# A change to a kernel

A Trainium2 kernel in Tile for eight cores. Each change is traced through the code before it is run; then its result is given, and at the end why.

## The inputs

From the reference program:

~~~python
kernel_name = 'mk_adaln_d1_jaxref_r8_d9799a'
~~~

The reference program's inputs, by name, type and shape, before any split over the cores:

~~~text
L0_attn_x: bfloat16 [8, 512, 128]
L0_attn_Wq: bfloat16 [128, 1024]
L0_attn_Wk: bfloat16 [128, 1024]
L0_attn_Wv: bfloat16 [128, 1024]
L0_attn_Wo: bfloat16 [1024, 128]
L0_attn_rel_emb: bfloat16 [32, 16]
L0_ffn_gate_w: bfloat16 [2, 128]
L0_ffn_w1: bfloat16 [2, 128, 512]
L0_ffn_b1: bfloat16 [2, 512]
L0_ffn_w2: bfloat16 [2, 512, 128]
L0_ffn_b2: bfloat16 [2, 128]
L0_ffn_sw1: bfloat16 [128, 512]
L0_ffn_sb1: bfloat16 [512]
L0_ffn_sw2: bfloat16 [512, 128]
L0_ffn_sb2: bfloat16 [128]
L0_c: bfloat16 [8, 128]
L0_wmod: bfloat16 [128, 768]
~~~

## The kernel

This version passes the check below.

~~~python
import numpy as np
import ml_dtypes
from concourse import mybir
import concourse.bass as bass
from concourse.kernels.custom_comms.mesh import tile_mesh_allgather_device
BF = mybir.dt.bfloat16
HF = mybir.dt.float16
F32 = mybir.dt.float32
AF = mybir.ActivationFunctionType
ALU = mybir.AluOpType
AX = mybir.AxisListType
BUCKET_STARTS = [0, 1, 2, 3, 4, 5, 6, 7, 8, 12, 16, 23, 32, 46, 64, 91]
ALPHA = 3.5
def input_shard_spec():
    b = ("core_a", "core_b", "hbm")
    return {"L0_attn_x": (b, None, None), "L0_c": (b, None)}
def _bucket(d):
    n = -d
    base = 16 if n < 0 else 0
    n = abs(n)
    return base + sum(1 for s in BUCKET_STARTS[1:] if n >= s)
def kernel(tc, ins, outs):
    nc = tc.nc
    x_d, c_d = ins["L0_attn_x"], ins["L0_c"]
    out_d = outs[0]
    groups = [list(range(8))]
    E = mybir.EngineType
    oh = np.zeros((32, 512 + 128), np.float32)
    for i in range(511):
        oh[_bucket(255 - i), i] += 1.0
        oh[15, i] -= 1.0
    oh[31, 512:] += 1.0
    oh[15, 512:] -= 1.0
    oh_d = nc.inline_tensor(oh.astype(ml_dtypes.bfloat16), name="oh_tab")
    eye = np.eye(128, dtype=np.float32)
    idh_d = nc.inline_tensor(eye.astype(np.float16), name="idh_tab")
    idb_d = nc.inline_tensor(np.concatenate([eye[::-1], eye], 1).astype(ml_dtypes.bfloat16), name="idb_tab")
    with tc.sbuf_pool(name="const", bufs=1) as cp, tc.sbuf_pool(name="work", bufs=2) as wp, \
            tc.psum_pool(name="ps", bufs=1) as ps, tc.manual_schedule(engines={E.PE, E.Activation, E.DVE}):
        def mm(out, lhsT, rhs, start, stop, **kw):
            return nc.tensor.matmul(out, lhsT, rhs, start=start, stop=stop, **kw)
        def misc(shape, dtype=F32):
            return ps.tile(shape, dtype, name="m", tag="m", bufs=2)
        def big(shape=(128, 1024), dtype=F32):
            return ps.tile(list(shape), dtype, name="S", tag="S", bufs=3)
        wsrc = cp.tile([128, 512], BF, name="wsrc")
        nc.vector.memset(wsrc[:], 0.0)
        epsc = cp.tile([128, 1], F32, name="epsc")
        nc.vector.memset(epsc[:], 1e-5)
        nc.scalar.preload_act_table_set("natural_log_exp_and_others")
        x = cp.tile([128, 2, 2, 128], BF, name="x")
        nc.sync.dma_start(out=x[:], in_=x_d[0].rearrange("(h p b) d -> p h b d", p=128, b=2))
        rel = cp.tile([32, 16], BF, name="rel")
        nc.scalar.dma_start(out=rel[:], in_=ins["L0_attn_rel_emb"][:, :])
        oht = cp.tile([32, 640], BF, name="oht")
        nc.sync.dma_start(out=oht[:], in_=oh_d[:, :])
        ccol = cp.tile([128, 1], BF, name="ccol")
        nc.gpsimd.dma_start(out=ccol[:], in_=c_d.rearrange("o d -> d o"))
        idh = cp.tile([128, 128], HF, name="idh")
        nc.sync.dma_start(out=idh[:], in_=idh_d[:, :])
        wmod = cp.tile([128, 6, 128], BF, name="wmod")
        wk = cp.tile([128, 1024], BF, name="wk")
        wq = cp.tile([128, 1024], BF, name="wq")
        wv = cp.tile([128, 1024], BF, name="wv")
        nc.scalar.dma_start(out=wmod[:], in_=ins["L0_wmod"].rearrange("k (s d) -> k s d", s=6))
        nc.sync.dma_start(out=wk[:], in_=ins["L0_attn_Wk"][:, :])
        nc.sync.dma_start(out=wq[:], in_=ins["L0_attn_Wq"][:, :])
        idb = cp.tile([128, 256], BF, name="idb")
        nc.sync.dma_start(out=idb[:], in_=idb_d[:, :])
        flip = idb[:, 0:128]
        nc.sync.dma_start(out=wv[:], in_=ins["L0_attn_Wv"][:, :])
        rows = cp.tile([14, 128], BF, name="rows")
        nc.gpsimd.dma_start(out=rows[0:8, :], in_=ins["L0_ffn_b1"].rearrange("e (c p) -> (e c) p", p=128))
        nc.gpsimd.dma_start(out=rows[8:12, :], in_=ins["L0_ffn_sb1"].rearrange("(c p) -> c p", p=128))
        nc.gpsimd.dma_start(out=rows[12:14, :], in_=ins["L0_ffn_gate_w"][:, :])
        ones = cp.tile([128, 128], BF, name="ones")
        nc.gpsimd.memset(ones[:], 1.0)
        v = cp.tile([128, 4, 16, 65], HF, name="v")
        nc.gpsimd.memset(v[:, :, :, 64:65], 1.0)
        tiny = cp.tile([128, 1], F32, name="tiny")
        nc.gpsimd.memset(tiny[:], 1e-30)
        wps = big()
        def warm(n):
            for _ in range(n):
                mm(wps[:, 0:512], wsrc[:, 0:128], wsrc[:], True, True)
        warm(5)
        L_p = misc([16, 512])
        mm(L_p[:, 0:511], rel[:], oht[:, 0:511], True, True)
        L = cp.tile([16, 512], BF, name="L")
        nc.scalar.copy(L[:, 0:511], L_p[:, 0:511])
        T = [cp.tile([128, 2, 346], BF, name=f"T{p}") for p in range(8)]
        def load_T(p, eng):
            eng.dma_start(out=T[p][:], in_=bass.AP(L_dram, 2 * p * 512, [[1, 128], [512, 2], [1, 346]]))
        L_dram = nc.dram_tensor("L_dram", [16, 512], BF)
        nc.sync.dma_start(out=L_dram[:, 0:511], in_=L[:, 0:511])
        en = cp.tile([128, 1], F32, name="en")
        nc.scalar.activation(en[:], ccol[:], AF.Exp, scale=-1.0)
        def ln_stats(blocks, tag):
            n = len(blocks)
            st = wp.tile([128, n, 6], F32, name="st" + tag)
            mv = wp.tile([128, n, 2], F32, name="mv" + tag)
            for i, b in enumerate(blocks):
                nc.vector.bn_stats(st[:, i, :], b)
            for i, b in enumerate(blocks):
                nc.vector.bn_aggr(mv[:, i, :], st[:, i, :])
            return mv
        def ln_rstd(mv, n, tag):
            lv = wp.tile([128, n, 1], F32, name="lv" + tag)
            nc.scalar.activation(lv[:], mv[:, :, 1:2], AF.Ln, bias=epsc[:])
            rs = wp.tile([128, n, 1], F32, name="rs" + tag)
            nc.scalar.activation(rs[:], lv[:], AF.Exp, scale=-0.5)
            return rs
        mv = ln_stats([x[:, b // 2, b % 2, :] for b in range(4)], "1")
        rs = ln_rstd(mv, 4, "1")
        nc.vector.tensor_scalar(en[:], en[:], 1.0, None, ALU.add)
        sg = cp.tile([128, 1], F32, name="sg")
        nc.vector.reciprocal(sg[:], en[:])
        shl = cp.tile([128, 2], BF, name="shl")
        nc.vector.tensor_tensor(shl[:, 0:1], sg[:], ccol[:], ALU.mult)
        nc.vector.scalar_tensor_tensor(shl[:, 1:2], ccol[:], sg[:], shl[:, 0:1], ALU.mult, ALU.subtract)
        modc_p = misc([128, 4])
        for j, sl in enumerate((1, 4, 0, 3)):
            for t in range(2):
                mm(modc_p[:, j:j + 1], wmod[:, sl, :], shl[:, t:t + 1], t == 0, t == 1)
        warm(1)
        xn = cp.tile([128, 4, 128], HF, name="xn")
        for b in range(4):
            nc.vector.tensor_scalar(xn[:, b, :], x[:, b // 2, b % 2, :], mv[:, b, 0:1], rs[:, b, :], ALU.subtract, ALU.mult)
        modc = cp.tile([128, 4], F32, name="modc")
        nc.vector.tensor_scalar(modc[:, 0:2], modc_p[:, 0:2], 1.0, None, ALU.add)
        nc.vector.tensor_copy(modc[:, 2:4], modc_p[:, 2:4])
        ca1, cb1, sa, sb = (modc[:, j:j + 1] for j in range(4))
        sq = cp.tile([128, 2, 8, 8], F32, name="sq")
        for i, w in enumerate((wk, wq)):
            nc.scalar.activation(sq[:, i], w[:].rearrange("k (p s f) -> k p s f", p=8, f=16)[:, :, :, 0], AF.Square)
        sqr = cp.tile([128, 16], BF, name="sqr")
        load_T(0, nc.sync)
        wo = cp.tile([128, 8, 128], BF, name="wo")
        w1 = cp.tile([128, 3, 512], BF, name="w1")
        w2 = cp.tile([128, 12, 128], BF, name="w2")
        b2 = cp.tile([1, 3, 128], BF, name="b2")
        load_T(1, nc.sync)
        load_T(2, nc.sync)
        nc.sync.dma_start(out=wo[:], in_=ins["L0_attn_Wo"].rearrange("(c p) d -> p c d", p=128))
        for p in range(3, 8):
            load_T(p, nc.sync)
        nc.sync.dma_start(out=w1[:, 0:2, :], in_=ins["L0_ffn_w1"].rearrange("e d h -> d e h"))
        nc.sync.dma_start(out=w1[:, 2, :], in_=ins["L0_ffn_sw1"][:, :])
        nc.sync.dma_start(out=w2[:, 0:8, :], in_=ins["L0_ffn_w2"].rearrange("e (c p) d -> p (e c) d", p=128))
        nc.sync.dma_start(out=w2[:, 8:12, :], in_=ins["L0_ffn_sw2"].rearrange("(c p) d -> p c d", p=128))
        nc.sync.dma_start(out=b2[:, 0:2, :], in_=ins["L0_ffn_b2"].rearrange("(o e) d -> o e d", o=1))
        nc.sync.dma_start(out=b2[:, 2, :], in_=ins["L0_ffn_sb2"].rearrange("(o d) -> o d", o=1))
        hT_p = misc([128, 4, 128], HF)
        for b in range(4):
            nc.tensor.transpose(hT_p[:, b, :], xn[:, b, :], idh[:])
        hT = cp.tile([128, 512], HF, name="hT")
        for h in range(2):
            nc.vector.tensor_scalar(hT[:, h * 256:(h + 1) * 256].rearrange("k (p b) -> k b p", b=2), hT_p[:, 2 * h:2 * h + 2, :],
                                    ca1, sa, ALU.mult, ALU.add)
        QT = [[None, None] for _ in range(8)]
        KT = [None] * 8
        def proj_k(p, split=False):
            t = misc([128, 512])
            mm(t[:], wk[:, p * 128:(p + 1) * 128], hT[:], True, True)
            KT[p] = cp.tile([128, 512], HF, name=f"KT{p}")
            if split:
                nc.vector.tensor_copy(KT[p][:, 0:256], t[:, 0:256])
                nc.vector.tensor_copy(KT[p][:, 256:512], t[:, 256:512])
            else:
                nc.vector.tensor_copy(KT[p][:], t[:])
        def proj_q(p, hf, copy=None):
            t = misc([128, 256])
            mm(t[:], wq[:, p * 128:(p + 1) * 128], hT[:, hf * 256:hf * 256 + 256], True, True)
            QT[p][hf] = cp.tile([128, 256], HF, name=f"QT{p}_{hf}")
            (copy or nc.vector.tensor_copy)(QT[p][hf][:], t[:])
        def proj_v(b, i, copy=None):
            t = misc([128, 512])
            mm(t[:], hT[:, b * 128:(b + 1) * 128], wv[:, i * 512:(i + 1) * 512], True, True)
            (copy or nc.vector.tensor_copy)(v[:, b, i * 8:(i + 1) * 8, 0:64], t[:].rearrange("k (h d) -> k h d", d=64))
        ed = cp.tile([128, 16, 1], F32, name="ed")
        vp = cp.tile([128, 2, 16, 65], HF, name="vp")
        R = cp.tile([128, 2, 8, 4], F32, name="R")
        nshift = cp.tile([128, 8], F32, name="nshift")
        BAND = [{}, {}]
        for hf in range(2):
            for kb in range(4):
                lo = max(hf * 256, (kb - 1) * 128)
                hi = min(hf * 256 + 256, kb * 128 + 218)
                if hi > lo:
                    BAND[hf][kb] = (lo - hf * 256, lo - kb * 128 + 128, hi - lo)
        ctxn = [cp.tile([128, 2, 1024], HF, name=f"ctxn{h}") for h in range(2)]
        NS = 16
        St, Pt = {}, {}
        def scores(s, j):
            hf, p = divmod(s, 8)
            S = St[s, j] = big()
            for i in range(2):
                kb = 2 * j + i
                for h in range(2):
                    r = slice(64 * h, 64 * h + 64)
                    mm(S[:, h * 512 + i * 256:h * 512 + i * 256 + 256], KT[p][r, kb * 128:(kb + 1) * 128], QT[p][hf][r, :],
                       i == 0, False, tile_position=(64 * h, 0), skip_group_check=True)
        def bias(s, j):
            hf, p = divmod(s, 8)
            S = St[s, j]
            for h in range(2):
                for i in range(2):
                    kb = 2 * j + i
                    if kb in BAND[hf]:
                        q0, t0, w = BAND[hf][kb]
                        o = h * 512 + i * 256 + q0
                        mm(S[:, o:o + w], flip, T[p][:, h, t0:t0 + w], False, True, skip_group_check=True)
        def expo(s, j):
            P = Pt[s, j] = wp.tile([128, 2, 2, 256], BF, name="P", tag="P", bufs=8)
            nc.scalar.activation(P[:].rearrange("k a b q -> k (a b q)"), St.pop((s, j))[:], AF.Exp, bias=nshift[:, s % 8:s % 8 + 1])
        def ctx(s):
            hf, p = divmod(s, 8)
            C = misc([128, 4, 65])
            Ps = [Pt.pop((s, 0)), Pt.pop((s, 1))]
            for qb in range(2):
                for h in range(2):
                    for kb in range(4):
                        vt = vp[:, kb - 2] if (kb > 2 * hf + qb + 1) else v[:, kb]
                        mm(C[:, qb * 2 + h, :], Ps[kb // 2][:, h, kb % 2, qb * 128:(qb + 1) * 128], vt[:, 2 * p + h, :],
                           kb == 0, kb == 3)
            nc.vector.reciprocal(R[:, hf, p, :], C[:, :, 64])
            nc.vector.tensor_tensor(
                ctxn[hf][:, :, p * 128:(p + 1) * 128].rearrange("k q (h d) -> k q h d", h=2),
                C[:, :, 0:64].rearrange("k (q h) d -> k q h d", q=2),
                R[:, hf, p, :].rearrange("k (q h o) -> k q h o", q=2, o=1).to_broadcast([128, 2, 2, 64]), ALU.mult)
        K = {}
        def late_consts():
            rT_p = misc([128, 14], BF)
            nc.tensor.transpose(rT_p[:], rows[:], idb[0:14, 128:142])
            rT = K["rT"] = cp.tile([128, 14], F32, name="rT")
            nc.vector.tensor_copy(rT[:], rT_p[:])
            rep = cp.tile([128, 2, 128], BF, name="rep")
            for t in range(2):
                nc.gpsimd.tensor_copy(rep[:, t, :], shl[:, t:t + 1].to_broadcast([128, 128]))
            g_p = misc([128, 2, 128])
            for s in range(2):
                for t in range(2):
                    mm(g_p[:, s, :], rep[:, t, :], wmod[:, 2 + 3 * s, :], t == 0, t == 1)
            graw = cp.tile([128, 256], F32, name="graw")
            nc.vector.tensor_copy(graw[:], g_p[:].rearrange("k a d -> k (a d)"))
            gs = cp.tile([128, 256], F32, name="gs")
            ga = cp.tile([128, 256], F32, name="ga")
            nc.gpsimd.tensor_scalar(gs[:], graw[:], 0.0, 2.0, ALU.is_ge, ALU.mult)
            nc.gpsimd.tensor_scalar(gs[:], gs[:], -1.0, None, ALU.add)
            nc.gpsimd.tensor_tensor(ga[:], gs[:], graw[:], ALU.mult)
            nc.gpsimd.tensor_scalar(ga[:], ga[:], 0.25, None, ALU.max)
            nc.gpsimd.tensor_tensor(ga[:], ga[:], gs[:], ALU.mult)
            wos = K["wos"] = cp.tile([128, 8, 128], BF, name="wos")
            nc.gpsimd.tensor_tensor(wos[:], wo[:], ga[:, 0:128].unsqueeze(1).to_broadcast([128, 8, 128]), ALU.mult)
            w2s = K["w2s"] = cp.tile([128, 12, 128], BF, name="w2s")
            nc.gpsimd.tensor_tensor(w2s[:], w2[:], ga[:, 128:256].unsqueeze(1).to_broadcast([128, 12, 128]), ALU.mult)
            bt = cp.tile([1, 128], F32, name="bt")
            nc.gpsimd.tensor_tensor(bt[:], b2[:, 0, :], b2[:, 1, :], ALU.add)
            nc.gpsimd.tensor_tensor(bt[:], bt[:], b2[:, 2, :], ALU.add)
            b2s = K["b2s"] = cp.tile([1, 128], BF, name="b2s")
            nc.gpsimd.tensor_tensor(b2s[:], bt[:], ga[0:1, 128:256], ALU.mult)
            g0r = K["g0r"] = cp.tile([128, 2, 128], BF, name="g0r")
            nc.gpsimd.tensor_copy(g0r[:, 0, :], rT[:, 12:13].to_broadcast([128, 128]))
            ng = cp.tile([128, 1], F32, name="ng")
            nc.gpsimd.tensor_scalar(ng[:], rT[:, 13:14], -1.0, None, ALU.mult)
            nc.gpsimd.tensor_copy(g0r[:, 1, :], ng[:].to_broadcast([128, 128]))
        ctxT = [cp.tile([128, 8, 256], HF, name=f"ctxT{h}") for h in range(2)]
        W = [{}, {}]
        def tr(hf, p0, n, copy=None):
            tp = misc([128, n, 256], HF)
            for i in range(n):
                for qb in range(2):
                    nc.tensor.transpose(tp[:, i, qb * 128:(qb + 1) * 128],
                                        ctxn[hf][:, qb, (p0 + i) * 128:(p0 + i + 1) * 128], idh[:])
            (copy or nc.vector.tensor_copy)(ctxT[hf][:, p0:p0 + n, :], tp[:])
        def attn_out(hf):
            w = W[hf]
            w["x1"] = wp.tile([128, 2, 128], F32, name="x1", tag="x1")
            o_p = misc([128, 2, 128])
            for b in range(2):
                for p in range(8):
                    mm(o_p[:, b, :], ctxT[hf][:, p, b::2], K["wos"][:, p, :], p == 0, p == 7)
            nc.vector.tensor_tensor(w["x1"][:], o_p[:], x[:, hf], ALU.add)
            w["mv"] = ln_stats([w["x1"][:, b, :] for b in range(2)], "2")
        def ln2_rstd(hf):
            W[hf]["rs"] = ln_rstd(W[hf]["mv"], 2, "2")
        def ln2(hf):
            w = W[hf]
            n2 = wp.tile([128, 2, 128], HF, name="n2", tag="n2")
            for b in range(2):
                nc.vector.tensor_scalar(n2[:, b, :], w["x1"][:, b, :], w["mv"][:, b, 0:1], w["rs"][:, b, :], ALU.subtract, ALU.mult)
            h2_p = misc([128, 256], HF)
            for b in range(2):
                nc.tensor.transpose(h2_p[:, b * 128:(b + 1) * 128], n2[:, b, :], idh[:])
            h2 = w["h2"] = wp.tile([128, 256], HF, name="h2", tag="h2")
            nc.vector.tensor_scalar(h2[:], h2_p[:], cb1, sb, ALU.mult, ALU.add)
            gd = misc([128, 256])
            for t in range(2):
                mm(gd[:], K["g0r"][:, t, :], h2[:], t == 0, t == 1)
            mk = w["mk"] = wp.tile([128, 2, 256], HF, name="mk", tag="mk")
            nc.vector.scalar_tensor_tensor(mk[:, 0, :], gd[:], 0.0, h2[:], ALU.is_ge, ALU.mult)
            nc.vector.tensor_tensor(mk[:, 1, :], h2[:], mk[:, 0, :], ALU.subtract)
            w["hid"] = wp.tile([128, 12, 256], BF, name="hid", tag="hid")
        def hidden(hf, k, hp, eng):
            w = W[hf]
            e, ch = divmod(k, 4)
            rhs = w["h2"][:] if e == 2 else w["mk"][:, e, :]
            mm(hp, w1[:, e, ch * 128:(ch + 1) * 128], rhs, True, True)
            rT = K["rT"]
            if eng is nc.scalar:
                nc.scalar.activation(w["hid"][:, k, :], hp, AF.Relu, bias=rT[:, k:k + 1])
            else:
                nc.vector.tensor_scalar(w["hid"][:, k, :], hp, rT[:, k:k + 1], 0.0, ALU.add, ALU.max)
        ORDER = [8, 9, 10, 11, 0, 1, 2, 3, 4, 5, 6, 7]
        def down(hf):
            w = W[hf]
            f_p = misc([128, 2, 128])
            for b in range(2):
                for n, k in enumerate(ORDER):
                    mm(f_p[:, b, :], w["hid"][:, k, b * 128:(b + 1) * 128], K["w2s"][:, k, :], n == 0, False)
                mm(f_p[:, b, :], ones[0:1, :], K["b2s"][:], False, True)
            w["fin"] = wp.tile([128, 258], BF, name="fin", tag="fin")
            nc.vector.tensor_tensor(w["fin"][:, 0:256].rearrange("k (b d) -> k b d", b=2), f_p[:], w["x1"][:], ALU.add)
            nc.gpsimd.tensor_copy(w["fin"][:, 256:258], K["badc"][:] if hf else ones[:, 0:2])
        def send(hf):
            every = wp.tile([128, 8, 258], BF, name="every", tag="every")
            tile_mesh_allgather_device(tc, every[:], W[hf]["fin"][:], "R p f -> S p R f", replica_groups=groups)
            nc.sync.dma_start(out=out_d[:, hf * 256:(hf + 1) * 256, :].rearrange("r (p b) d -> p r (b d)", b=2), in_=every[:, :, 0:256])
            return every
        def check_rows():
            mx = wp.tile([128, 2], F32, name="mx")
            nc.vector.tensor_reduce(mx[:, 0:1], R[:], AX.XYZ, ALU.max)
            nc.vector.tensor_reduce(mx[:, 1:2], R[:], AX.XYZ, ALU.min)
            bad = wp.tile([128, 2], BF, name="bad")
            nc.gpsimd.tensor_scalar(bad[:, 0:1], mx[:, 0:1], 1e30, None, ALU.is_gt)
            nc.gpsimd.tensor_scalar(bad[:, 1:2], mx[:, 1:2], 1e-30, None, ALU.is_lt)
            bad_p = misc([128, 2])
            mm(bad_p[:], ones[:], bad[:], True, True)
            badc = K["badc"] = cp.tile([128, 2], BF, name="badc")
            nc.vector.tensor_copy(badc[:], bad_p[:])
        def exact_attention():
            for h in range(16):
                p, r = h // 2, slice(64 * (h % 2), 64 * (h % 2) + 64)
                for q in range(4):
                    hf, qb = divmod(q, 2)
                    S = misc([128, 512])
                    band = [kb for kb in range(4) if abs(kb - q) <= 1]
                    mm(S[:], QT[p][hf][r, qb * 128:(qb + 1) * 128], KT[p][r, :], True, False, tile_position=(64 * (h % 2), 0), skip_group_check=True)
                    for kb in band:
                        t0 = (q - kb) * 128 + 128
                        w = min(128, 346 - t0)
                        mm(S[0:w, kb * 128:(kb + 1) * 128], T[p][:, h % 2, t0:t0 + w], flip, False, kb == band[-1], skip_group_check=True)
                    sb = wp.tile([128, 512], F32, name="xs", tag="xs")
                    far = min(512, (q + 2) * 128)
                    nc.vector.tensor_copy(sb[:, 0:far], S[:, 0:far])
                    if far < 512:
                        nc.vector.tensor_scalar(sb[:, far:512], S[:, far:512], dl[:, h:h + 1], None, ALU.add)
                    m = wp.tile([128, 3], F32, name="xm", tag="xm")
                    nc.vector.tensor_reduce(m[:, 0:1], sb[:], AX.X, ALU.max)
                    nc.vector.tensor_scalar(m[:, 1:2], m[:, 0:1], -1.0, None, ALU.mult)
                    Pq = wp.tile([128, 512], HF, name="xp", tag="xp")
                    nc.scalar.activation(Pq[:], sb[:], AF.Exp, bias=m[:, 1:2])
                    Pt_p = misc([128, 4, 128], HF)
                    for kb in range(4):
                        nc.tensor.transpose(Pt_p[:, kb, :], Pq[:, kb * 128:(kb + 1) * 128], idh[:])
                    Pk = wp.tile([128, 4, 128], HF, name="xk", tag="xk")
                    nc.vector.tensor_copy(Pk[:], Pt_p[:])
                    C = misc([128, 65])
                    for kb in range(4):
                        mm(C[:], Pk[:, kb, :], v[:, kb, h, :], kb == 0, kb == 3)
                    nc.vector.reciprocal(m[:, 2:3], C[:, 64:65])
                    nc.vector.tensor_scalar(ctxn[hf][:, qb, h * 64:(h + 1) * 64], C[:, 0:64], m[:, 2:3], None, ALU.mult)
        def fallback(every):
            cnt = wp.tile([1, 1], F32, name="cnt")
            nc.vector.tensor_reduce(cnt[:], every[0:1, :, 256:258], AX.XYZ, ALU.add)
            cnti = wp.tile([1, 1], mybir.dt.int32, name="cnti")
            nc.vector.tensor_copy(cnti[:], cnt[:])
            rv = nc.values_load(cnti[:], min_val=0, max_val=4096)
            with tc.If(rv > 0):
                exact_attention()
                for hf in range(2):
                    tr(hf, 0, 4)
                    tr(hf, 4, 4)
                    attn_out(hf)
                    ln2_rstd(hf)
                    ln2(hf)
                    for k in range(12):
                        hp = misc([128, 256])
                        hidden(hf, k, hp[:], nc.vector)
                    down(hf)
                    send(hf)
        proj_k(0, split=True)
        proj_q(0, 0, nc.scalar.copy)
        with nc.allow_low_precision(reason="a scale estimate only"):
            nc.vector.tensor_reduce(sqr[:].rearrange("k (a p) -> k a p", a=2), sq[:], AX.X, ALU.add)
        ss_p = misc([128, 32])
        mm(ss_p[:, 0:16], ones[:], sqr[:], True, True)
        mm(ss_p[:, 16:32], oht[:, 512:640], rel[:], True, True)
        scores(0, 0)
        lss = cp.tile([128, 16], F32, name="lss")
        nc.scalar.activation(lss[:], ss_p[:, 0:16], AF.Ln, bias=tiny[:])
        nc.scalar.activation(ed[:, :, 0], ss_p[:, 16:32], AF.Exp)
        dl = cp.tile([128, 16], F32, name="dl")
        nc.scalar.copy(dl[:], ss_p[:, 16:32])
        lsum = cp.tile([128, 8], F32, name="lsum")
        nc.vector.tensor_tensor(lsum[:], lss[:, 0:8], lss[:, 8:16], ALU.add)
        sgm = cp.tile([128, 8], F32, name="sgm")
        nc.scalar.activation(sgm[:], lsum[:], AF.Exp, scale=0.5)
        nc.vector.tensor_scalar(nshift[:], sgm[:], -ALPHA, None, ALU.mult)
        bias(0, 0)
        proj_k(1)
        proj_q(1, 0, nc.scalar.copy)
        proj_v(0, 0, nc.scalar.copy)
        proj_v(0, 1)
        extras = {
            5: lambda: tr(0, 0, 4),
            9: lambda: (tr(0, 4, 4), attn_out(0)),
            10: lambda: (ln2_rstd(0), ln2(0)),
            13: lambda: tr(1, 0, 4),
        }
        hA = list(ORDER)
        for s in range(NS):
            scores(s, 1)
            if s + 1 < NS:
                scores(s + 1, 0)
            bias(s, 1)
            if s + 1 < NS:
                bias(s + 1, 0)
            expo(s, 0)
            expo(s, 1)
            if s == 0:
                proj_k(2)
                proj_q(2, 0)
                proj_v(1, 0)
                proj_v(1, 1)
                proj_v(2, 0)
                proj_v(2, 1)
            if s == 1:
                proj_v(3, 0)
                proj_v(3, 1)
                for i in range(2):
                    nc.gpsimd.tensor_tensor(vp[:, i], v[:, 2 + i], ed[:].to_broadcast([128, 16, 65]), ALU.mult)
            if s + 3 < NS:
                hf, p = divmod(s + 3, 8)
                if hf == 0:
                    proj_k(p)
                proj_q(p, hf)
            if s >= 2:
                ctx(s - 2)
            if s == NS - 1:
                ctx(s - 1)
            if s == 3:
                late_consts()
            if s in extras:
                extras[s]()
            if 11 <= s <= 14:
                for _ in range(3):
                    hp = misc([128, 256])
                    hidden(0, hA.pop(0), hp[:], nc.vector)
            if s == 15:
                down(0)
                send(0)
        ctx(NS - 1)
        check_rows()
        tr(1, 4, 4)
        attn_out(1)
        ln2_rstd(1)
        ln2(1)
        for g in range(3):
            t = big((128, 4, 256))
            for i in range(4):
                hidden(1, ORDER[4 * g + i], t[:, i, :], nc.scalar if i % 2 else nc.vector)
        down(1)
        fallback(send(1))
~~~

## The check

Each version is built for the chip and then run in the instruction-level simulator with its race detector on. The run must end, and the outputs must be finite and agree with the reference within bounds. A version can fail by a data race, a semaphore race, a deadlock, NaN or inf, wrong values, a read of memory that it has not written, or a refusal by the build. The simulator fills memory that was never written with NaN and refuses most reads of bytes that still belong to an earlier tile. Tile gives a tile its slot at its first write; tiles of one tag take their slots in the order in which the code first writes them, while other ready work may be reordered; a deadlock over slots is found when the kernel is built.

## Change 1, to the kernel above

~~~diff
--- before.py
+++ after.py
@@ -10,7 +10,7 @@
 ALU = mybir.AluOpType
 AX = mybir.AxisListType
 BUCKET_STARTS = [0, 1, 2, 3, 4, 5, 6, 7, 8, 12, 16, 23, 32, 46, 64, 91]
-ALPHA = 3.5
+ALPHA = 4.5
 def input_shard_spec():
     b = ("core_a", "core_b", "hbm")
     return {"L0_attn_x": (b, None, None), "L0_c": (b, None)}
~~~

### Trace

1. The diff has one hunk: `ALPHA = 3.5` becomes `ALPHA = 4.5`. The name is read once, in `nc.vector.tensor_scalar(nshift[:], sgm[:], -ALPHA, None, ALU.mult)`. The tile touched is `nshift`, [128, 8] F32, pool `const`. No shape, tag, bank, semaphore or index is altered.

2. Legality and order. The immediate is still an fp32 constant on VectorE, with an SBUF input and an SBUF output. `nshift` is still written once, before the loop over `s`. `expo` reads it as `bias=nshift[:, s % 8:s % 8 + 1]`: column 0 for s=0 and s=8, column 7 for s=7 and s=15. All eight columns are written by the single instruction. The instruction stream on the main path is the same as before, so the slots of tags `m` (2), `S` (3) and `P` (8) are taken in the same order. Races, slot deadlocks and stale reads gain no new path there.

3. What `nshift` measures. `sq` squares one column in 16 of `wk` and `wq`, which gives 8 columns per 128-column pair. The reduce adds those 8, and the `ones` matmul adds over 128 partitions. Each of the `ss_p` columns 0 to 15 therefore sums 1024 squares, about 1024 σ². `lsum` adds the two logs and `Exp` with scale 0.5 gives `sgm` ≈ 1024 σq σk. A score is a 64-term dot product of values with variance about 128 σq² and 128 σk², so its spread is 8·128·σq·σk = 1024 σq σk. Thus `sgm` is roughly one standard deviation of the scores, and the subtracted shift moves from 3.5 to 4.5 of them.

4. Does the result depend on the shift? In `ctx`, `C[:, :, 64]` is the sum of P times the ones column of `v`, or times `ed` in `vp`, while columns 0 to 63 are P times the values. Both carry the factor exp(-shift), the same for every key and query of a pair because the `ones` matmul gives every partition the same sum. `nc.vector.reciprocal(R...)` and the multiply cancel it. Mathematically the output is unchanged.

5. Can a row sum underflow? P is BF, whose exponent range is that of fp32, and C accumulates in FP32 PSUM. The weight scale is not printed. For σ = 1/√128 the spread is 8, so the shift goes from 28 to 36. Even a weak row with a maximum of 0 gives e^-36 ≈ 2e-16, and R ≈ 4e15. A typical row maximum near 24 gives e^-12. Both are far from 1e-38. For σ = 0.02 the spread is 0.4 and the shift is 1.8, with no pressure at all. With a spread of 16 the shift is 72; a row maximum near 40 leaves e^-32, still safe.

6. Can precision be lost in a narrower type? `v` and `vp` are HF but are not scaled by the shift. P's relative rounding in bf16 is independent of magnitude while it stays normal. Only keys some 50 or more below the row's best could flush, and their weight is nil. `ctxn` is HF but holds normalised values, since R multiplies C before that write. The fp16 range is never applied to the shifted quantity.

7. Overflow side. A larger shift lowers every exponent, so `S + nshift` peaks lower than before. Infinity becomes less likely.

8. Does `check_rows` now fire? `bad` is set for R above 1e30, meaning a row sum below 1e-30, or R below 1e-30. Reaching 1e-30 needs every score of a row to lie at least 69 under the shift. With a spread of 8 that means a row maximum under -33, which 512 keys practically exclude. The second test moves further off. Were the first to fire, `tc.If(rv > 0)` enters `exact_attention`, which subtracts the true row maximum (`m[:, 1:2]`) and does not read `nshift`, so the values would be recomputed without ALPHA.

9. Weighing. No ordering, space or legality item is touched. The riskiest new quantity is the smaller P feeding `nc.vector.reciprocal(R[:, hf, p, :], C[:, :, 64])`. The normalisation in `ctx` cancels the factor, and the range of BF and FP32 covers one more standard deviation. The residual doubt is an unprinted weight scale large enough to reach the guard and the unusual fallback path. The forecast is that the version passes.

Verdict before the run: it passes the check (chance of passing: 94 in 100).

### Result

The version passed the check.

## Why change 1 passed

A near version produced NaN or inf:

~~~text
concourse.bass_interp.WorkerFailure: Worker process crashed during simulation: 1 (exit code 1), 2 (exit code 1), 3 (exit code 1), 4 (exit code 1), 5 (exit code 1), 6 (exit code 1), 7 (exit code 1), 8 (exit code 1)
Worker 1 raised bass_rust.NonfiniteError: dt.float32@S_251_set:[[1024, 128], [1, 1024]]_acted has 61 nonfinite elements, 0.046539306640625%
(The other workers' errors are in this exception's `raised`, and on stderr.)
~~~

From that version to this one:

~~~diff
--- before.py
+++ after.py
@@ -11,5 +11,5 @@
 AX = mybir.AxisListType
 BUCKET_STARTS = [0, 1, 2, 3, 4, 5, 6, 7, 8, 12, 16, 23, 32, 46, 64, 91]
-ALPHA = 0.0
+ALPHA = 4.5
 def input_shard_spec():
     b = ("core_a", "core_b", "hbm")
~~~

The edit sets the constant subtracted before the exponential: `nc.vector.tensor_scalar(nshift[:], sgm[:], -ALPHA, None, ALU.mult)`, read by `expo` as `bias=nshift[:, s % 8:s % 8 + 1]`. The code gives the rule. The factor exp(`nshift`) is equal for all keys and queries of a pair, because `mm(ss_p[:, 0:16], ones[:], sqr[:], True, True)` gives every partition the same sum. It stands in both the values and the ones column, so `nc.vector.reciprocal(R[:, hf, p, :], C[:, :, 64])` and the multiply cancel it. What remains is range.

The near version shows the upper end. With `ALPHA = 0.0` the bias is zero, and the message reports 61 nonfinite elements of a [128, 1024] float32 tile, 61/131072 = 0.0465%. The `S` name, the `_acted` suffix and the whole [128, 1024] pattern point to the activation in `expo`, the only activation that reads a whole `S` tile. With a zero bias its exp becomes infinite for scores above about 88.7, the fp32 limit. The scores are the same in both versions, and at 4.5 the run is finite. At 4.5 overflow needs a score above 88.7 plus 4.5 `sgm`.

The lower end is where 4.5 is riskier than 3.5: row sums shrink. P is BF with fp32's exponent range and C is FP32. `check_rows` flags R above 1e30, and `exact_attention` then subtracts each row's own maximum. The pass does not show whether that branch ran.

On a chip. No chip run of this version is shown, and a pass in the simulator leaves that open.

The trace in hindsight. The forecast was right. Step 4 decided it, with steps 5 and 8 for the range. Step 3 is rougher than it reads: it leaves out the modulation by `ca1, sa` and the relative bias that `bias` adds, so `sgm` may understate the spread of the scores. Steps 5 and 8 took their spreads (8, 0.4, 16) from a guess, as the weight scale is not printed. The near run shows that the small ones do not fit: a score above 88.7 would be 11 spreads of 8, yet 61 stood in one tile. At spread 16 it is about 5.5 spreads, so the real one is likely larger still. Step 7's remark on overflow named the side that the near version broke. The result settles that the outputs stay finite and within bounds; it leaves open whether the guard of step 8 fired.

To carry over. When the constant of a softmax shift changes, check that numerator and denominator carry the identical factor, then bound both ends: exp overflow of the largest score and the smallest row sum in the types of P and C, along with any guard on it.
